# A change to a kernel

A Trainium2 kernel in raw Bass. Each change is traced through the code before it is run; then its result is given, and at the end why.

## The inputs

The reference program's inputs, by name, type and shape:

~~~text
L0_attn_x: float32 [4, 512, 128]
L0_attn_w_qkv: float32 [128, 384]
L0_attn_w_proj: float32 [128, 128]
L0_ffn_Wg: float32 [8, 128, 128]
L0_ffn_Wu: float32 [8, 128, 128]
L0_ffn_Wd: float32 [8, 128, 128]
L0_ffn_Wr: float32 [128, 8]
L0_ffn_temperature: float32 [1]
L1_attn_Wq: float32 [128, 128]
L1_attn_bq: float32 [128]
L1_attn_Wk: float32 [128, 128]
L1_attn_bk: float32 [128]
L1_attn_Wv: float32 [128, 128]
L1_attn_bv: float32 [128]
L1_attn_Wo: float32 [128, 128]
L1_attn_bo: float32 [128]
L1_ffn_router_w: float32 [32, 128]
L1_ffn_router_bias: float32 [32]
L1_ffn_gate_w: float32 [32, 128, 128]
L1_ffn_up_w: float32 [32, 128, 128]
L1_ffn_down_w: float32 [32, 128, 128]
L1_ffn_sgate_w: float32 [512, 128]
L1_ffn_sup_w: float32 [512, 128]
L1_ffn_sdown_w: float32 [128, 512]
~~~

## The kernel

This version passes the check below. Parts that the changes do not touch are left out, as marked.

~~~python
import math
from contextlib import ExitStack
import numpy as np
import concourse.bass as bass
from concourse import mybir
F32 = mybir.dt.float32
F32R = mybir.dt.float32r
U32 = mybir.dt.uint32
I32 = mybir.dt.int32
ALU = mybir.AluOpType
ACT = mybir.ActivationFunctionType
AX = mybir.AxisListType.X
P = 128
class Signal:
    def __init__(self, sem, step=1):
        self.sem, self.step, self.base = sem, step, 0
        self.inc = sem, step
    def __call__(self, n):
        return self.sem, self.base + n * self.step
    def ends(self, n):
        self.base += n * self.step
def build(nc, a, out):
    B, S, D = a["x"].shape
    T = B * S
    NT = T // P
    TB = S // P
    GW = 4 * P
    NG = T // GW
    PE, DVE, SCL, POOL, SP = nc.tensor, nc.vector, nc.scalar, nc.gpsimd, nc.sync
    with ExitStack() as ctx:
        def sb(name, shape, dt=F32, scope=ctx):
            return scope.enter_context(nc.sbuf_tensor(name, shape, dt))
        def signal(name, step=1):
            return Signal(ctx.enter_context(nc.semaphore(name)), step)
        banks = ctx.enter_context(nc.psum_tensor("banks", [P, 8, 512], F32))
        bank = [banks[:, n, :] for n in range(8)]
# ... lines 37 to 47 left out
        ones, before = sb("ones", [P, P]), sb("before", [P, P])
# ... lines 49 to 135 left out
        def DV(instruction):
            instruction.then_inc(*dve_chain.inc)
            links["dve"] += 1
            DVE.wait_ge(*dve_chain(links["dve"]))
        def PO(instruction):
            instruction.then_inc(*pool_chain.inc)
            links["pool"] += 1
            POOL.wait_ge(*pool_chain(links["pool"]))
        def keep_busy(n, b):
            for _ in range(n):
                PE.matmul(b[:, 0:3 * D], ident[:, :], wqkv[:, :], start=True, stop=True)
        def keep_warm(n, b):
            for _ in range(n):
                PE.matmul(b[:, 0:P], ident[:, :], ident[:, :], start=True, stop=True)
# ... lines 150 to 157 stand in the diff
                for t in ts:
                    last = DVE.bn_stats(out=stats[:, t, :], in_=x[:, t, :])
                DV(last)
                for t in ts:
# ... lines 162 to 164 left out
            def power(self, g):
                r = rstd[:, 4 * g:4 * g + 4]
                POOL.wait_ge(*var_ready(self.order[g] + 1))
                POOL.tensor_tensor(r, r, mhalf[:, 4 * g:4 * g + 4], ALU.pow).then_inc(*rstd_ready.inc)
            def normalise(self, g):
                DVE.wait_ge(*rstd_ready(self.order[g] + 1))
                if self.first:
                    DVE.wait_ge(*norms[self.first // NG - 1].transposed(g))
                for t in range(4 * g, 4 * g + 4):
# ... lines 174 to 181 stand in the diff
                    last = PE.transpose(bank[b][:, t * P:(t + 1) * P], xn[:, 4 * g + t, :], ident[:, :])
                last.then_inc(*xT_transposed.inc)
            def copy(self, g, b=6):
# ... lines 185 to 194 stand in the diff
                self.w = sb(f"w{name}", [P, 3, P], F32, scope)
                self.high, self.low = (sb(f"w_{n}{name}", [P, 2, P], F32R, scope) for n in ("high", "low"))
        kept = [Expert(f"{n}") for n in range(4)]
        sg = [sb(f"sg{p}", [P, GW]) for p in range(2)]
# ... lines 199 to 203 left out
        scaled_done, wtab_ready, sorted_low_ready = signal("scaled_done"), signal("wtab_ready"), signal("sorted_low_ready")
        gate_done, up_done, down_done = signal("gate_done"), signal("up_done"), signal("down_done")
        silu_done, hidden_done, added = signal("silu_done"), signal("hidden_done"), signal("added")
# ... lines 207 to 210 left out
        top = sb("top", [P, NT, 8])
# ... lines 212 to 214 left out
        class FFN0:
            E = 8
            PARTS = ((0, 1), (1, 2), (2, NG))
            @staticmethod
            def logits(g, norm):
                PE.wait_ge(*norm.ready(g))
# ... lines 221 to 236 left out
            def route(n):
# ... lines 238 to 240 left out
                total, none = (red[k][:, ids] for k in "ab")
# ... lines 242 to 282 left out
        NE, TOPK, SHARED = 32, 4, 4
        ROWS = P // 2
        PAIRS_OF_TILES = (T * TOPK // ROWS + NE) // 2
        QUADS = PAIRS_OF_TILES // 4
# ... lines 287 to 293 left out
        expert_rows = nc.dram_tensor("expert_rows", (TOPK * T + 4 * QUADS * P, D), F32, kind="Internal").ap()
# ... lines 295 to 300 left out
        class Routed:
            loaded = signal("routed_loaded", 16)
            w, scratch = sb("routed_w", [P, NE, 3 * P]), sb("routed_scratch", [P, 64 * P])
        routed = Routed()
        def parts_of(flat):
            taken = [0]
            def part(*shape):
                start = taken[0]
                taken[0] += math.prod(shape)
                piece = flat[:, start:taken[0]]
                return piece if len(shape) == 1 else piece.rearrange("p (a b) -> p a b", b=shape[1])
            return part
        mask_ready, rank_mm, rows_ready, dispatched = signal("mask_ready"), signal("rank_mm"), signal("rows_ready"), signal("dispatched", 16)
# ... lines 314 to 317 left out
        pair_mm, silu_ready, hr_ready, hrT_mm, hrT_ready = (signal(n) for n in ("pair_mm", "silu_ready", "hr_ready", "hrT_mm", "hrT_ready"))
        rows_mm, rows_out_ready = signal("rows_mm"), signal("rows_out_ready")
        back_loaded = [signal(f"back_loaded{g}", 16) for g in range(NG)]
        third_dispatched, last_dispatched = signal("third_dispatched", 16), signal("last_dispatched", 16)
        dispatched_of = [dispatched] * (NG - 2) + [third_dispatched, last_dispatched]
        pair_added, stored = signal("pair_added"), signal("stored", 16)
        shared_added, combined = signal("shared_added"), signal("combined")
        pe_register = [PE.alloc_register(f"pe_expert{n}") for n in range(8)]
        act_register = [SCL.alloc_register(f"act_expert{n}") for n in range(8)]
        act_row_register = [SCL.alloc_register(f"act_row{n}") for n in range(4)]
        sp_register = [SP.alloc_register(f"sp_row{n}") for n in range(16)]
        hot, product, mask = (r[n] for n in "bcd")
# ... lines 330 to 333 left out
        class Sorted:
            def __init__(self, name, scope, norm, splits, steps, ins, outs, following, output=None):
# ... lines 336 to 348 left out
                self.power, self.whole = own_sb("power", [P, 4, TOPK]), own_sb("whole", [P, 4, TOPK])
# ... lines 350 to 352 left out
            SOON = dict(variance=0, normalised=1, transposes=2, copy=3, logits=3, split=4, scores=4, top=4, hot=5, counted=5,
                        exp=5, rank=5, weights=6, rows=6, low=7)
            FIRST_TABLE = (1, 2, 3)
            SPREAD = dict(SOON, top=5, hot=6, counted=6, rank=6, weights=7, rows=7, low=9)
            def scalar_split(self, g):
                cols = slice(g * GW, (g + 1) * GW)
                SCL.wait_ge(*up_done(self.first // NG * (g + 1)))
                SCL.wait_ge(*self.norm.ready(g))
                SCL.copy(x_high[:, cols], xnT[:, cols]).then_inc(*x_high_ready.inc)
# ... lines 362 to 374 stand in the diff
                ts, ids = range(4 * g, 4 * g + 4), slice(4 * g, 4 * g + 4)
                self.norm.statistics(g, updated[g])
                yield "variance"
                self.norm.normalise(g)
                yield "normalised"
                power, whole = self.power[:, :, :], self.whole[:, :, :]
                logits = bank[7][:, 0:P].rearrange("p (t e) -> p t e", e=NE)
# ... lines 382 to 385 left out
                DVE.tensor_tensor(power, top[:, ids, 0:TOPK], top[:, ids, 0:1].broadcast_to([P, 4, TOPK]), ALU.subtract).then_inc(*route_exp_in.inc)
# ... lines 387 to 398 left out
                DVE.tensor_tensor(mask[:, ids, :], product4[:, :, 0, :], product4[:, :, 1, :], ALU.add).then_inc(*mask_ready.inc)
                DVE.wait_ge(*mask_ready(g + 1))
# ... lines 401 to 407 left out
                total = red["a"][:, ids]
# ... lines 409 to 418 left out
                rank = bank[7][:, P:2 * P].rearrange("p (t e) -> p t e", e=NE)
# ... lines 420 to 425 left out
            def vector_low(self, g):
                cols = slice(g * GW, (g + 1) * GW)
                DVE.wait_ge(*x_high_ready(self.splits + g + 1))
                DVE.tensor_tensor(x_low[:, cols], xnT[:, cols], x_high[:, cols], ALU.subtract).then_inc(*sorted_low_ready.inc)
# ... lines 430 to 440 left out
            def tensor_rank(self, g):
                PE.wait_ge(*mask_ready(g + 1))
                rank = bank[7][:, P:2 * P]
# ... lines 444 to 585 left out
            def vector_shared_add(self, g):
                xg = x[:, 4 * g:4 * g + 4, :]
# ... lines 588 to 603 left out
            def tensor_down(self, s, experts):
                g, e = divmod(s - self.first, SHARED)
                PE.wait_ge(*hidden_done(s + 1))
                if e == 0 and g > 1:
                    PE.wait_ge(*shared_added(g - 1))
# ... lines 609 to 616 left out
            def tiles(self, room):
# ... lines 618 to 626 left out
                back = [home.rearrange("p (t n d) -> p t n d", n=TOPK, d=D)
# ... lines 628 to 640 left out
                def quad(signal_of_quad, q):
                    return signal_of_quad(q + 1)
# ... lines 643 to 648 stand in the diff
                                     expert_rows[g * TOPK * GW:(g + 1) * TOPK * GW, :].rearrange("(t p n) d -> p t (n d)", p=P, n=TOPK)
                                     ).then_inc(*back_loaded[g].inc)
# ... lines 651 to 653 left out
                    SP.wait_ge(*table_ready(1))
                    load_rows(0)
                    SP.wait_ge(*room)
                    SP.wait_ge(*dispatched(4 * TOPK * (NG - 2)))
                    for q in range(QUADS):
                        if q == HALF_QUADS:
                            SP.wait_ge(*third_dispatched(4 * TOPK))
                        if q == FIRST_QUADS:
                            SP.wait_ge(*table_ready(2))
                            SP.wait_ge(*last_dispatched(4 * TOPK))
                        if q > 2:
                            SP.wait_ge(*quad(tT_mm, q - 3))
                            SP.wait_ge(*goal_ready(q - 2))
                        if q > 0 and q % 2 == 0:
                            load_rows(q)
                        for i in range(3 if q > 2 else 4):
                            for h in range(2):
                                row = SP.snap(sp_register[8 * h + 4 * (q % 2) + i], min_val=0, max_val=NE * T - ROWS)
                                SP.dma_start(tile[q % 3][ROWS * h:ROWS * h + ROWS, i, :], sorted_rows[bass.ds(row, ROWS), :]).then_inc(
# ... lines 673 to 675 left out
                    for p in range(6):
                        SP.wait_ge(*returned[p](4 * len(range(p, BACK_QUADS, 6))))
                    load_back(0)
                    load_back(1)
                    if self.output is not None:
                        for p in range(6):
                            SP.wait_ge(*returned[p](4 * len(range(p, THREE_QUADS, 6))))
                        load_back(2)
                        self.store(0)
                        self.store(1)
                    for p in range(6):
                        SP.wait_ge(*returned[p](4 * len(range(p, QUADS, 6))))
# ... lines 688 to 696 stand in the diff
                            self.following.power(0)
                        POOL.wait_ge(*goal_ready(q + 1))
# ... lines 699 to 702 left out
                def scalar_engine():
# ... lines 704 to 718 left out
                    def silu(q):
                        SCL.wait_ge(*quad(pair_mm, q))
                        if q == 0:
                            SCL.wait_ge(*hidden_done(self.now))
# ... lines 723 to 768 left out
                def vector_engine():
# ... lines 770 to 774 left out
                    def goals(q):
                        rows, js = tile[q % 3], slice(4 * q, 4 * q + 4)
# ... lines 777 to 831 left out
                    else:
                        self.vector_sum(0)
                        for s in late:
                            self.vector_shared(s)
                            g, e = divmod(s - self.first, SHARED)
                            if s == self.now:
                                self.vector_sum(1)
                            if g == 3 and e == 0:
# ... lines 840 to 847 stand in the diff
                    def transposes(q):
                        PE.wait_ge(*loaded(q))
                        for i in range(4):
                            last = PE.transpose(bank[q % 2][:, i * P:(i + 1) * P], tile[q % 3][:, i, 0:D], ident[:, :])
                        last.then_inc(*tT_mm.inc)
# ... lines 853 to 859 left out
                    def weights(q, i, h, cols):
# ... lines 861 to 863 left out
                    def gate_up_rows(q):
                        PE.wait_ge(*odd_ready(q + 1))
                        for i in range(4):
                            for h in range(2):
                                rows = slice(i * P + ROWS * h, i * P + ROWS * h + ROWS)
# ... lines 869 to 876 left out
                    def down_rows(q):
                        PE.wait_ge(*quad(hrT_ready, q))
                        for i in range(4):
                            for h in range(2):
                                rows = slice(i * P + ROWS * h, i * P + ROWS * h + ROWS)
# ... lines 882 to 887 left out
                    for n in range(QUADS):
# ... lines 889 to 891 left out
                        elif n:
                            PE.wait_ge(*shared_added(2))
# ... lines 894 to 917 left out
                sync_engine()
                pool_engine()
# ... lines 920 to 927 stand in the diff
                dispatched.ends(4 * TOPK * (NG - 2))
                third_dispatched.ends(4 * TOPK)
                last_dispatched.ends(4 * TOPK)
# ... lines 931 to 938 left out
                for s in back_loaded:
                    s.ends(1)
            def store(self, g):
                SP.wait_ge(*self.combined[g])
                SP.dma_start(self.output[:, 4 * g:4 * g + 4, :], x[:, 4 * g:4 * g + 4, :]).then_inc(*stored.inc)
# ... lines 944 to 979 stand in the diff
            for s in (gate_done, up_done, down_done, silu_done, hidden_done):
                s.ends(steps)
            for s in (w_high_ready, w_low_ready):
                s.ends(sum(loaded))
# ... lines 984 to 987 left out
        def load_experts(experts, source, n):
            for e, expert in enumerate(experts):
                SP.dma_start(expert.w[:, :, :], source[e:e + 1, :, :, :].rearrange("o p k n -> p (o k) n")).then_inc(*expert_loaded[n].inc)
        def high_part(expert, i):
            SCL.wait_ge(*expert_loaded[i // 4](4))
            SCL.copy(expert.high[:, :, :], expert.w[:, 0:2, :]).then_inc(*w_high_ready.inc)
        def low_part(expert, i, engine=POOL):
            engine.wait_ge(*w_high_ready(i + 1))
            engine.tensor_tensor(expert.low[:, :, :], expert.w[:, 0:2, :], expert.high[:, :, :], ALU.subtract).then_inc(*w_low_ready.inc)
        def ffn0(updated, outer, norm, srt=None, following=None):
# ... lines 998 to 1004 left out
            rows, STEPS = FFN0.E, NG * FFN0.E
# ... lines 1006 to 1024 left out
            def add(engine, s):
                g = s // rows
                xg = x[:, 4 * g:4 * g + 4, :]
# ... lines 1028 to 1031 left out
            def sync_engine():
# ... lines 1033 to 1039 left out
                if srt:
                    for c in range(8):
                        SP.dma_start(routed.w[:, 4 * c:4 * c + 4, :], a["ffn1_w"][4 + 4 * c:8 + 4 * c, :, :, :]
                                     .rearrange("e k c n -> k e (c n)")).then_inc(*routed.loaded.inc)
            def pool_engine():
                def low(g):
# ... lines 1046 to 1059 left out
                for s in range(POOL_ADDS):
# ... lines 1061 to 1067 left out
                    if srt and s == rows - 1:
                        srt.norm.power(0)
                    for g in range(NG - 1):
                        if following and s == rows * (g + 1) + 1:
# ... lines 1072 to 1079 stand in the diff
                norm.copy(0)
                SCL.wait_ge(*norm.ready(0))
                SCL.copy(x_high[:, 0:GW], xnT[:, 0:GW]).then_inc(*x_high_ready.inc)
# ... lines 1083 to 1090 left out
                def scale(s):
# ... lines 1092 to 1101 left out
                for s in range(now):
                    if s < STEPS:
                        SCL.wait_ge(*gate_done(s + 1))
                        if s > 1:
                            SCL.wait_ge(*hidden_done(s - 1))
# ... lines 1107 to 1127 left out
            def vector_engine():
                def split(g):
# ... lines 1130 to 1285 left out
        def attn0(updated, scope, norm):
# ... lines 1287 to 1517 left out
                def evict_k(b):
                    DVE.wait_ge(*k_mm(b + 1))
                    DVE.tensor_copy(kT[:, b * S:(b + 1) * S], bank[3 * (b % 2) + 1][:, :]).then_inc(*k_ready.inc)
# ... lines 1521 to 1651 left out
                def reciprocals(b):
                    DVE.wait_ge(*sv_mm(2 * b + 2))
                    DVE.reciprocal(R1[:, :], bank[2][:, 0:P]).then_inc(*total_ready.inc)
# ... lines 1655 to 1658 left out
                def residual(b):
                    xb = x[:, b * TB:(b + 1) * TB, :]
                    DVE.wait_ge(*pr_mm(b + 1))
                    DVE.tensor_tensor(xb, bank[2][:, :].rearrange("p (j d) -> p j d", d=D), xb, ALU.add).then_inc(*res_done.inc)
# ... lines 1663 to 1677 left out
            def tensor_engine():
# ... lines 1679 to 1743 left out
                def values3(q):
                    PE.wait_ge(*e3t_ready(4 * q + 2))
                    PE.wait_ge(*e3t_ready(4 * q + 3))
                    for j in range(TB):
                        for i in range(4 * q, 4 * q + 4):
                            b, k, rows = item(i)
# ... lines 1750 to 1778 left out
                def scores1(i):
# ... lines 1780 to 1788 left out
                    rows = slice(b * S + t * P, b * S + (t + 1) * P)
# ... lines 1790 to 1851 left out
                def output(b):
                    PE.wait_ge(*svT_ready(b + 1))
                    for j in range(TB):
                        last = PE.matmul(bank[2][:, j * P:(j + 1) * P], svT[b % 2][:, j * P:(j + 1) * P], wproj[:, :], start=True, stop=True)
                    last.then_inc(*pr_mm.inc)
# ... lines 1857 to 1865 left out
                for b in range(B + 1):
# ... lines 1867 to 1869 left out
                    def turned(n):
                        if TURNED[b][n]:
                            turn_maxima(*TURNED[b][n])
# ... lines 1873 to 1917 left out
        def attn1(earlier, outer, norm, srt):
# ... lines 1919 to 1921 left out
            NW = 2 * S // P - 1
            HALVES = [range(0, NW, 2), range(1, NW, 2)]
            WA = len(HALVES[0])
            SC = 1.0 / math.sqrt(8.0)
            Ew, EwT = ([own(f"{n}{h}", [P, len(HALVES[h]), P]) for h in range(2)] for n in ("Ew", "EwT"))
            mw, sw = own("mw", [P, B, NW]), own("sw", [P, B, NW])
            oT, qT, kT = zip(*([own(f"{n}{p}", [P, S]) for n in ("oT", "qT1", "kT1")] for p in range(2)))
            vw1 = own("vw1", [P, (NW + 1) * D])
# ... lines 1930 to 1952 stand in the diff
                    SCL.activation(qT[b % 2][:, :], bank[0][:, :], ACT.Identity, bias=bq1[:, 0:1], scale=SC).then_inc(*q_ready.inc)
                def evict_k(b):
                    SCL.wait_ge(*k_mm(b + 1))
                    SCL.activation(kT[b % 2][:, :], bank[1][:, :], ACT.Identity, bias=bk1[:, 0:1]).then_inc(*k_ready.inc)
                def evict_v(b, parts=(0, 1)):
                    for h, n in ((0, 4), (1, NW - 4)):
                        if h not in parts:
                            continue
                        SCL.wait_ge(*v_mm(2 * b + h + 1))
                        SCL.copy(vw[b % 2][:, 4 * h * D:(4 * h + n) * D], bank[2 + h][:, 0:n * P]).then_inc(*v_ready.inc)
                def exp(b, h):
                    SCL.wait_ge(*mw_ready(2 * b + h + 1))
                    if b > 0:
                        SCL.wait_ge(*ewT_mm(2 * b + h - 1))
                    for k in range(len(HALVES[h])):
                        w = WA * h + k
                        last = SCL.activation(Ew[h][:, k, :], bank[h][:, k * P:(k + 1) * P], ACT.Exp, bias=mw[:, b, w:w + 1],
                                              accum_out=sw[:, b, w:w + 1])
                    last.then_inc(*ew_ready.inc)
                def evict(b, h):
                    SCL.wait_ge(*ewT_mm(2 * b + h + 1))
                    if b > 0:
                        SCL.wait_ge(*ov_mm(2 * b + h - 1))
                    SCL.copy(EwT[h][:, :, :].rearrange("p w q -> p (w q)"), bank[2 + h][:, 0:len(HALVES[h]) * P]).then_inc(*ewT_ready.inc)
                def averages(b):
                    bo, o = bank[4 + b % 2], oT[b % 2]
                    SCL.wait_ge(*ov_mm(2 * b + 2))
                    if b > 1:
                        SCL.wait_ge(*res_done(b - 1))
                    SCL.activation(o[:, 0:64], bo[:, 0:64], ACT.Identity, bias=bv1[:, 0:1])
                    SCL.activation(o[:, 64:S - 64], bo[:, 64:S - 64], ACT.Identity, bias=bv1[:, 0:1], scale=0.5)
                    SCL.activation(o[:, S - 64:S], bo[:, S - 64:S], ACT.Identity, bias=bv1[:, 0:1]).then_inc(*oT_ready.inc)
                SCL.wait_ge(*bias_ready(1))
                SCL.activation(primed[:, :], off_center[:, :], ACT.Exp)
# ... lines 1987 to 2015 stand in the diff
                    srt.scalar_shared(s)
                    if s == LATE["copy"]:
                        srt.norm.copy(LAST)
# ... lines 2019 to 2022 left out
            def vector_engine():
                def maximum(b, h):
                    k = len(HALVES[h])
                    DVE.wait_ge(*sc_mm(2 * b + h + 1))
                    DVE.tensor_reduce(out=mw[:, b, WA * h:WA * h + k], in_=bank[h][:, 0:k * P].rearrange("p (w c) -> p w c", c=P),
                                      axis=AX, op=ALU.max, negate=True).then_inc(*mw_ready.inc)
                def scale(b, h):
                    k = len(HALVES[h])
                    total = sw[:, b, WA * h:WA * h + k]
                    DVE.wait_ge(*ew_ready(2 * b + h + 1))
                    DV(DVE.reciprocal(total, total))
                    DVE.tensor_tensor(Ew[h][:, :, :], Ew[h][:, :, :], total.unsqueeze(2).broadcast_to([P, k, P]), ALU.mult).then_inc(*ew_scaled.inc)
                def residual(b):
                    xs = x[:, b * TB:(b + 1) * TB, :]
                    DVE.wait_ge(*po_mm(b + 1))
                    DVE.tensor_tensor(xs, bank[6][:, :].rearrange("p (j d) -> p j d", d=D), xs, ALU.add).then_inc(*res_done.inc)
                pieces = [srt.vector_group(b, done) for b in range(B)]
                tables, srt.rest_of_vector = srt.vector_first_table(), srt.vector_rest_table()
                def routed_piece(b, piece):
                    assert next(pieces[b]) == piece
                def last_shared_add():
                    xg = x[:, 3 * TB:4 * TB, :]
# ... lines 2045 to 2092 stand in the diff
                    if g and e == 0:
                        srt.vector_shared_add(g - 1)
                    for piece in Sorted.VECTOR[1:]:
# ... lines 2096 to 2104 left out
            def tensor_engine():
# ... lines 2106 to 2108 left out
                def project_q(b):
                    PE.wait_ge(*norm.ready(b))
                    if b:
                        PE.wait_ge(*ew_ready(2 * b - 1))
                    PE.matmul(bank[0][:, :], wq1[:, :], columns(b), start=True, stop=True).then_inc(*q_mm.inc)
                def project_k(b):
                    if b:
                        PE.wait_ge(*ew_ready(2 * b))
                    PE.matmul(bank[1][:, :], wk1[:, :], columns(b), start=True, stop=True).then_inc(*k_mm.inc)
                def project_v(b, parts=(0, 1)):
# ... lines 2119 to 2127 left out
                def scores(b, h):
                    PE.wait_ge(*q_ready(b + 1))
                    PE.wait_ge(*k_ready(b + 1))
                    for k, w in enumerate(HALVES[h]):
                        win = slice(w * 64, w * 64 + P)
                        last = PE.matmul(bank[h][:, k * P:(k + 1) * P], qT[b % 2][:, win], kT[b % 2][:, win], start=True, stop=True)
# ... lines 2134 to 2140 stand in the diff
                def values(b, h):
                    bo = bank[4 + b % 2]
                    PE.wait_ge(*ewT_ready(2 * b + h + 1))
                    if b > 1:
                        PE.wait_ge(*oT_ready(b - 1))
                    for k, w in enumerate(HALVES[h]):
# ... lines 2147 to 2153 stand in the diff
                    PE.wait_ge(*bank6_free[b])
                    PE.matmul(bank[6][:, :], ones[:, :], bo1[:, :].unsqueeze(1).broadcast_to([P, TB, D]), start=True, stop=False,
# ... lines 2156 to 2161 left out
                def last_shared_down(e):
                    PE.wait_ge(*hidden_done(e + 1 - SHARED))
                    for j in range(4):
                        last = PE.matmul(bank[5][:, j * P:(j + 1) * P], hT[e % 2][:, j * P:(j + 1) * P], kept[e].w[:, 2, :],
                                         start=False, stop=e == j == SHARED - 1, skip_group_check=True)
                    last.then_inc(*down_done.inc)
                tables, srt.rest_of_tensor = srt.tensor_first_table(), srt.tensor_rest_table()
                PE.wait_ge(*silu_done(-1))
                project_q(0)
                PE.wait_ge(*silu_done(0))
# ... lines 2172 to 2214 stand in the diff
                        srt.tensor_gate_up(s + 1, kept)
                    if s == LATE["transposes"]:
                        srt.norm.transposes(LAST, 3)
# ... lines 2218 to 2244 left out
        with ExitStack() as scope:
            one = Sorted("0", scope, norms[3], NG, 32, 3, 9, norms[4])
            ffn0(updated, scope, norms[2], srt=one)
# ... lines 2248 to 2255 stand in the diff
    import concourse.bacc as _bacc
    from concourse import mybir as _mybir
# ... lines 2258 to 2260 left out
    rows = lambda w: w.reshape(4, P, w.shape[1])
# ... lines 2262 to 2283 left out
~~~

## The check

Each version is built for the chip and then run in the instruction-level simulator with its race detector on. The run must end, and the outputs must be finite and agree with the reference within bounds. A version can fail by a data race, a semaphore race, a deadlock, NaN or inf, wrong values, a read of memory that it has not written, or a refusal by the build. The simulator fills memory that was never written with NaN and refuses most reads of bytes that still belong to an earlier tile.

## Change 1, to the kernel above

~~~diff
--- before.py
+++ after.py
@@ -150,8 +150,9 @@
         var_ready, rstd_ready, xn_ready = signal("var_ready"), signal("rstd_ready"), signal("xn_ready")
         xT_transposed, xT_ready = signal("xT_transposed"), signal("xT_ready")
         class Norm:
-            def __init__(self, first, order=None):
+            def __init__(self, first, order=None, turn=None):
                 self.first, self.order = first, order or range(first, first + NG)
+                self.turn = turn or self.order
             def statistics(self, g, ready):
                 ts = range(4 * g, 4 * g + 4)
                 DVE.wait_ge(*ready)
@@ -174,8 +175,8 @@
                     last = DVE.tensor_scalar(xn[:, t, :], x[:, t, :], mv[:, t, 0:1], rstd[:, t:t + 1], ALU.subtract, ALU.mult)
                 last.then_inc(*xn_ready.inc)
             def transposes(self, g, meanwhile=0, b=6):
-                if self.order[g]:
-                    PE.wait_ge(*xT_ready(self.order[g]))
+                if self.turn[g]:
+                    PE.wait_ge(*xT_ready(self.turn[g]))
                 keep_busy(meanwhile, bank[6])
                 PE.wait_ge(*xn_ready(self.order[g] + 1))
                 for t in range(4):
@@ -185,10 +186,10 @@
                 SCL.wait_ge(*self.transposed(g))
                 SCL.copy(xnT[:, g * GW:(g + 1) * GW], bank[b][:, :]).then_inc(*xT_ready.inc)
             def transposed(self, g):
-                return xT_transposed(self.order[g] + 1)
+                return xT_transposed(self.turn[g] + 1)
             def ready(self, g):
-                return xT_ready(self.order[g] + 1)
-        norms = [Norm(NG * n) for n in range(4)] + [Norm(16, (16, 17, 19, 21)), Norm(20, (18, 20, 22, 23))]
+                return xT_ready(self.turn[g] + 1)
+        norms = [Norm(NG * n) for n in range(4)] + [Norm(16, (16, 17, 18, 20), (16, 17, 19, 20)), Norm(20, (19, 21, 22, 23), (18, 21, 22, 23))]
         x_high, x_low = sb("x_high", [P, T], F32R), sb("x_low", [P, T], F32R)
         class Expert:
             def __init__(self, name, scope=ctx):
@@ -362,13 +363,11 @@
             def scalar_exp(self, g):
                 SCL.wait_ge(*route_exp_in(self.ins + g + 1))
                 SCL.activation(self.power[:, :, :], self.power[:, :, :], ACT.Tanh, scale=0.5).then_inc(*route_exp_done.inc)
-            def pool_dispatch(self, g, power_after, other_after=(), other_norm=None):
+            def pool_dispatch(self, g, power_ahead_of):
                 POOL.wait_ge(*rows_ready(g + 1))
                 for i in range(4 * TOPK):
-                    if i == power_after and g < NG - 1:
-                        self.norm.power(g + 1)
-                    if i in other_after:
-                        other_norm.power(2 + other_after.index(i))
+                    if i in power_ahead_of:
+                        self.norm.power(power_ahead_of[i])
                     POOL.indirect_dma_start(sorted_rows, bass.IndirectOffsetOnAxis(self.row_of[:, g, i:i + 1], 0),
                                             rows_x[:, 4 * g + i // TOPK, :], None).then_inc(*dispatched_of[g].inc)
             def vector_group(self, g, updated):
@@ -643,6 +642,7 @@
                 def loaded(q):
                     return tile_loaded[q % 3](8 * (q // 3) + 8)
                 SPLIT_AT = 12
+                LAST_HALVES = (slice(0, 2), slice(2, 4))
                 def sync_engine():
                     def load_back(g):
                         SP.dma_start(back[g].rearrange("p t n d -> p t (n d)"),
@@ -688,9 +688,15 @@
                     SP.wait_ge(*quad(rows_mm, QUADS - 1))
                     if self.output is None:
                         load_back(2)
-                    load_back(3)
-                    if self.output is not None:
+                        load_back(3)
+                    else:
+                        rows = expert_rows[3 * TOPK * GW:4 * TOPK * GW, :].rearrange("(t p n) d -> p t (n d)", p=P, n=TOPK)
+                        for ts in LAST_HALVES:
+                            SP.dma_start(back[3][:, ts, :, :].rearrange("p t n d -> p t (n d)"), rows[:, ts, :]).then_inc(*back_loaded[3].inc)
                         self.store(2)
+                        for n, ts in enumerate(LAST_HALVES):
+                            SP.wait_ge(*combined(4 + n))
+                            SP.dma_start(self.output[:, 12 + ts.start:12 + ts.stop, :], x[:, 12 + ts.start:12 + ts.stop, :]).then_inc(*stored.inc)
                 def pool_engine():
                     for q in range(QUADS):
                         if self.following and q == NORM_AT:
@@ -840,8 +846,9 @@
                                 self.vector_shared_add(2)
                             if g == 3 and e == 1:
                                 self.vector_sum(2)
-                        self.vector_sum(3, shared_next=True)
                         self.vector_shared_add(3)
+                        for n, ts in enumerate(LAST_HALVES):
+                            self.vector_sum(3, ts, back_loaded[3](n + 1))
                 def tensor_engine():
                     PE.wait_ge(*table_ready(1))
                     PE.wait_ge(*routed.loaded(8))
@@ -920,8 +927,9 @@
                 scalar_engine()
                 vector_engine()
                 tensor_engine()
-                for s in (mask_ready, rank_mm, rows_ready, shared_added, combined, sorted_low_ready):
+                for s in (mask_ready, rank_mm, rows_ready, shared_added, sorted_low_ready):
                     s.ends(NG)
+                combined.ends(NG - 1)
                 pair_added.ends(2)
                 for s in (count_mm, tiles_ready, upto_mm, spread_ready, spread_mm, table_ready):
                     s.ends(2)
@@ -944,36 +952,36 @@
             def pool_pair(self, g):
                 POOL.wait_ge(*self.back_here[g])
                 POOL.tensor_tensor(self.pair[g], self.back[g][:, :, 2, :], self.back[g][:, :, 3, :], ALU.add).then_inc(*pair_added.inc)
-            def vector_sum(self, g, shared_next=False):
-                for _ in self.vector_sums(g, shared_next):
+            def pool_combine(self, g):
+                xg, b, pair = x[:, 4 * g:4 * g + 4, :], self.back[g], self.pair[g]
+                POOL.wait_ge(*self.back_here[g])
+                PO(POOL.tensor_tensor(pair, b[:, :, 2, :], b[:, :, 3, :], ALU.add))
+                PO(POOL.tensor_tensor(pair, b[:, :, 0, :], pair, ALU.add))
+                PO(POOL.tensor_tensor(pair, b[:, :, 1, :], pair, ALU.add))
+                POOL.wait_ge(*self.shared[g])
+                POOL.tensor_tensor(xg, pair, xg, ALU.add).then_inc(*pair_added.inc)
+                self.combined[g] = self.paired[g]
+            def vector_sum(self, g, ts=slice(0, 4), landed=None):
+                for _ in self.vector_sums(g, ts, landed):
                     pass
-            def vector_sums(self, g, shared_next=False):
-                xg, b = x[:, 4 * g:4 * g + 4, :], self.back[g]
-                DVE.wait_ge(*self.back_here[g])
-                if not shared_next:
-                    DVE.wait_ge(*self.shared[g])
-                half = routed.scratch[:, (36 + 8 * (g % 2)) * P:(44 + 8 * (g % 2)) * P].rearrange("p (t n d) -> p t n d", n=2, d=D)
+            def vector_sums(self, g, ts=slice(0, 4), landed=None):
+                xg, b = x[:, 4 * g + ts.start:4 * g + ts.stop, :], self.back[g][:, ts, :, :]
+                DVE.wait_ge(*(landed or self.back_here[g]))
+                DVE.wait_ge(*self.shared[g])
+                half = routed.scratch[:, (36 + 8 * (g % 2)) * P:(44 + 8 * (g % 2)) * P].rearrange("p (t n d) -> p t n d", n=2, d=D)[:, ts, :, :]
                 DV(DVE.tensor_tensor(half, b[:, :, 0:2, :], b[:, :, 2:4, :], ALU.add))
                 yield
                 DV(DVE.tensor_tensor(xg, half[:, :, 0, :], xg, ALU.add))
-                last = DVE.tensor_tensor(xg, half[:, :, 1, :], xg, ALU.add)
-                if shared_next:
-                    DV(last)
-                    self.combined[g] = self.shared[g]
-                else:
-                    last.then_inc(*combined.inc)
+                DVE.tensor_tensor(xg, half[:, :, 1, :], xg, ALU.add).then_inc(*combined.inc)
                 yield
             def vector_combine(self, g):
                 xg, b = x[:, 4 * g:4 * g + 4, :], self.back[g]
                 DVE.wait_ge(*self.back_here[g])
                 DVE.wait_ge(*self.shared[g])
                 DV(DVE.tensor_tensor(xg, b[:, :, 0, :], xg, ALU.add))
-                yield
                 DV(DVE.tensor_tensor(xg, b[:, :, 1, :], xg, ALU.add))
-                yield
                 DVE.wait_ge(*self.paired[g])
                 DVE.tensor_tensor(xg, self.pair[g], xg, ALU.add).then_inc(*combined.inc)
-                yield
         def stage_ends(splits, steps, loaded, ins, outs):
             for s in (x_high_ready, logits_done):
                 s.ends(splits)
@@ -1072,8 +1080,8 @@
                             following.power(g)
                 if srt:
                     POOL.wait_ge(*zeroed(NE))
-                    for g, transfers in enumerate((6, 4, 3, 0)):
-                        srt.pool_dispatch(g, transfers)
+                    for g, power_ahead_of in enumerate(({6: 1}, {4: 2}, {3: 3}, {})):
+                        srt.pool_dispatch(g, power_ahead_of)
             def scalar_engine():
                 if first:
                     SCL.activation(primed[:, :], off_center[:, :], ACT.Silu)
@@ -1930,23 +1938,26 @@
             own("returns", [P, 8 * P])
             vw = [own("vw0", [P, (NW + 1) * D]), vw1]
             sc_mm, mw_ready, ew_ready, ew_scaled = (signal(n) for n in ("sc_mm", "mw_ready", "ew_ready", "ew_scaled"))
+            sums_ready, ew_divided = signal("sums_ready"), signal("ew_divided")
             ewT_mm, ewT_ready, ov_mm, oT_ready, po_mm = (signal(n) for n in ("ewT_mm", "ewT_ready", "ov_mm", "oT_ready", "po_mm"))
             done = [res_done(b + 1) for b in range(B)]
             steps = 4 * SHARED
-            LATE = dict(normalised=1, transposes=2, copy=2, logits=3, split=3, scores=3, top=4, hot=4, counted=4, exp=4, rank=5,
-                        weights=5, rows=5, low=6)
+            LATE = dict(normalised=2, transposes=3, copy=3, logits=4, split=4, scores=4, top=5, hot=5, counted=5, exp=5, rank=6,
+                        weights=6, rows=6, low=7)
             FIRST_TABLE = (0, 1, 2)
             now = srt.now
             LAST = B - 1
             def pool_engine():
                 norm.power(1)
                 earlier.pool_pair(2)
+                earlier.pool_combine(3)
+                norm.power(2)
                 srt.norm.power(0)
-                earlier.pool_pair(3)
-                srt.pool_dispatch(0, 8, (3, 9), norm)
-                srt.pool_dispatch(1, 1)
-                srt.pool_dispatch(2, 1)
-                srt.pool_dispatch(3, 0)
+                norm.power(3)
+                srt.pool_dispatch(0, {6: 1})
+                srt.pool_dispatch(1, {2: 2, 12: 3})
+                srt.pool_dispatch(2, {})
+                srt.pool_dispatch(3, {})
             def scalar_engine():
                 def evict_q(b):
                     SCL.wait_ge(*q_mm(b + 1))
@@ -1987,29 +1998,52 @@
                 evict_q(0)
                 evict_k(0)
                 evict_v(0, (0,))
-                for b in range(B):
-                    if b:
-                        srt.norm.copy(b - 1)
+                def divide(b, h):
+                    SCL.wait_ge(*sums_ready(2 * b + h - 1))
+                    for k in range(len(HALVES[h])):
+                        w = WA * h + k
+                        last = SCL.mul(Ew[h][:, k, :], Ew[h][:, k, :], sw[:, b, w:w + 1])
+                    last.then_inc(*ew_divided.inc)
+                exp(0, 0)
+                exp(0, 1)
+                evict_v(0, (1,))
+                evict(0, 0)
+                evict(0, 1)
+                norm.copy(1)
+                averages(0)
+                SCL.wait_ge(*earlier.back_here[2])
+                evict_q(1)
+                evict_k(1)
+                evict_v(1)
+                srt.norm.copy(0)
+                exp(1, 0)
+                exp(1, 1)
+                srt.scalar_exp(0)
+                norm.copy(2)
+                divide(1, 0)
+                divide(1, 1)
+                evict_q(2)
+                evict(1, 0)
+                evict(1, 1)
+                srt.scalar_split(0)
+                averages(1)
+                evict_k(2)
+                evict_v(2)
+                norm.copy(3, 7)
+                for b in (2, 3):
                     exp(b, 0)
+                    srt.norm.copy(b - 1)
                     exp(b, 1)
-                    if b == 0:
-                        evict_v(0, (1,))
-                    if b:
-                        srt.scalar_exp(b - 1)
-                        srt.scalar_split(b - 1)
-                        if b == 2:
-                            norm.copy(3)
+                    divide(b, 0)
+                    srt.scalar_exp(b - 1)
+                    divide(b, 1)
+                    if b < LAST:
+                        evict_q(b + 1)
                     evict(b, 0)
                     evict(b, 1)
-                    if b == 0:
-                        norm.copy(1)
+                    srt.scalar_split(b - 1)
                     averages(b)
-                    if b == 0:
-                        SCL.wait_ge(*earlier.back_here[2])
-                    if b == 1:
-                        norm.copy(2, 7)
                     if b < LAST:
-                        evict_q(b + 1)
                         evict_k(b + 1)
                         evict_v(b + 1)
                 for s in range(now):
@@ -2045,48 +2079,45 @@
                     DVE.wait_ge(*down_done(0))
                     DVE.scalar_tensor_tensor(out=xg, in0=bank[5][:, :].rearrange("p (j d) -> p j d", d=D), scalar=0.5,
                                              in1=xg, op0=ALU.mult, op1=ALU.add).then_inc(*shared_added.inc)
-                third, fourth = earlier.vector_combine(2), earlier.vector_combine(3)
+                def reciprocals(b, h):
+                    total = sw[:, b, WA * h:WA * h + len(HALVES[h])]
+                    DVE.wait_ge(*ew_ready(2 * b + h + 1))
+                    DVE.reciprocal(total, total).then_inc(*sums_ready.inc)
                 norm.normalise(1)
                 maximum(0, 0)
                 maximum(0, 1)
                 scale(0, 0)
                 scale(0, 1)
                 last_shared_add()
-                for b in range(B):
-                    if b:
-                        maximum(b, 0)
-                        maximum(b, 1)
-                        if b == 1:
-                            next(third)
-                        elif b == 2:
-                            norm.normalise(3)
-                        for piece in ("scores", "top"):
-                            routed_piece(b - 1, piece)
-                        if b > 1:
-                            scale(b, 0)
-                            scale(b, 1)
-                        for piece in ("hot", "counted", "weights", "rows"):
-                            routed_piece(b - 1, piece)
-                        if b == 1:
-                            scale(b, 0)
-                            scale(b, 1)
-                            next(third)
-                            norm.statistics(2, earlier.combined[2])
-                            for _ in fourth:
-                                pass
-                            norm.normalise(2)
+                earlier.vector_combine(2)
+                norm.statistics(2, earlier.combined[2])
+                residual(0)
+                routed_piece(0, "variance")
+                norm.normalise(2)
+                routed_piece(0, "normalised")
+                maximum(1, 0)
+                maximum(1, 1)
+                norm.statistics(3, earlier.combined[3])
+                routed_piece(0, "scores")
+                reciprocals(1, 0)
+                reciprocals(1, 1)
+                for piece in ("top", "hot", "counted", "weights", "rows"):
+                    routed_piece(0, piece)
+                norm.normalise(3)
+                residual(1)
+                routed_piece(1, "variance")
+                for b in (2, 3):
+                    maximum(b, 0)
+                    maximum(b, 1)
+                    routed_piece(b - 1, "normalised")
+                    srt.vector_low(b - 2)
+                    reciprocals(b, 0)
+                    reciprocals(b, 1)
+                    for piece in ("scores", "top", "hot", "counted", "weights", "rows"):
+                        routed_piece(b - 1, piece)
                     residual(b)
                     routed_piece(b, "variance")
-                    if b == 0:
-                        next(third)
-                    elif b == 1:
-                        norm.statistics(3, earlier.combined[3])
-                    if b > 1:
-                        srt.vector_low(b - 1)
-                    if b < LAST:
-                        routed_piece(b, "normalised")
-                    if b == 1:
-                        srt.vector_low(0)
+                srt.vector_low(2)
                 for s in range(now):
                     srt.vector_shared(s)
                     g, e = divmod(s, SHARED)
@@ -2134,7 +2165,7 @@
                     last.then_inc(*sc_mm.inc)
                 def turned(b, h):
                     PE.wait_ge(*v_ready(2 * b + 2))
-                    PE.wait_ge(*ew_scaled(2 * b + h + 1))
+                    PE.wait_ge(*(ew_divided(2 * b + h - 1) if b else ew_scaled(h + 1)))
                     for k in range(len(HALVES[h])):
                         last = PE.transpose(bank[2 + h][:, k * P:(k + 1) * P], Ew[h][:, k, :], ident[:, :])
                     last.then_inc(*ewT_mm.inc)
@@ -2147,7 +2178,7 @@
                         last = PE.matmul(bo[:, w * 64:w * 64 + P], vw[b % 2][:, w * D:(w + 1) * D], EwT[h][:, k, :],
                                          start=(h == k == 0), stop=(h == 1 and k == NW - WA - 1), skip_group_check=True)
                     last.then_inc(*ov_mm.inc)
-                bank6_free = (norm.ready(1), srt.norm.ready(0), norm.ready(3), srt.norm.ready(2))
+                bank6_free = (norm.ready(1), norm.ready(2), srt.norm.ready(1), srt.norm.ready(2))
                 def output(b):
                     if b == 0:
                         PE.wait_ge(*bias_ready(1))
@@ -2172,43 +2203,50 @@
                 project_k(0)
                 PE.wait_ge(*hidden_done(-1))
                 project_v(0, (0,))
-                for b in range(B):
+                scores(0, 0)
+                scores(0, 1)
+                norm.transposes(1)
+                PE.wait_ge(*hidden_done(0))
+                project_v(0, (1,))
+                last_shared_down(2)
+                last_shared_down(3)
+                turned(0, 0)
+                turned(0, 1)
+                values(0, 0)
+                values(0, 1)
+                output(0)
+                project_q(1)
+                project_k(1)
+                project_v(1)
+                for b in range(1, B):
                     scores(b, 0)
                     scores(b, 1)
-                    if b == 0:
-                        norm.transposes(1)
-                        PE.wait_ge(*hidden_done(0))
-                        project_v(0, (1,))
-                        last_shared_down(2)
-                        last_shared_down(3)
-                    else:
-                        srt.norm.transposes(b - 1)
-                        srt.tensor_logits(b - 1)
-                        if b == 2:
-                            norm.transposes(3)
-                        keep_busy(2, bank[5 - b % 2])
+                    srt.norm.transposes(b - 1)
+                    if b == 2:
+                        PE.wait_ge(*norm.ready(3))
+                    srt.tensor_logits(b - 1)
+                    if b == 1:
+                        norm.transposes(2)
+                    keep_busy(2, bank[5 - b % 2])
+                    if b < LAST:
+                        project_q(b + 1)
+                    turned(b, 0)
                     if b == 1:
                         srt.tensor_rank(0)
                         PE.wait_ge(*earlier.shared[3])
-                    turned(b, 0)
                     turned(b, 1)
                     values(b, 0)
-                    values(b, 1)
                     if b > 1:
                         srt.tensor_rank(b - 1)
-                    if b == 1:
-                        output(1)
-                        norm.transposes(2, 0, 7)
-                        project_q(2)
-                    else:
-                        if 0 < b < LAST:
-                            project_q(b + 1)
-                        output(b)
-                    if b == 0:
-                        project_q(1)
+                    values(b, 1)
                     if b < LAST:
                         project_k(b + 1)
+                    output(b)
+                    if b < LAST:
                         project_v(b + 1)
+                    if b == 1:
+                        PE.wait_ge(*rows_ready(1))
+                        norm.transposes(3, 0, 7)
                 srt.tensor_gate_up(0, kept)
                 for s in range(now):
                     if s < now - 1:
@@ -2248,8 +2286,7 @@
         with ExitStack() as scope:
             two = Sorted("1", scope, norms[5], 0, 0, 0, 0, None, out.rearrange("b (t p) d -> p (b t) d", p=P))
             attn1(one, scope, norms[4], two)
-        two.store(3)
-        SP.wait_ge(*stored(NG))
+        SP.wait_ge(*stored(NG + 1))
 _X = "x wqkv wproj Wr temp WrT rbias Wq Wk Wv Wo bq bk bv bo ffn0_w ffn1_w".split()
 def kernel(**inputs):
     import numpy as _np
~~~

### Trace

1. Hunks in order.
- Norm gains `turn`: `order` counts var/rstd/xn, and `turn` counts xT_transposed/xT_ready. The tuples for norms[4] and norms[5] change.
- pool_dispatch takes a dict mapping transfer index to norm group.
- sync_engine of tiles: with an output, group 3 of `back` loads as two DMAs on back_loaded[3], and x group 3 is stored as two DMAs on combined(4) and combined(5).
- vector_engine of tiles: vector_shared_add(3), then two half sums.
- `combined.ends(NG - 1)`.
- New pool_combine; vector_sums takes `ts, landed`; vector_combine is no longer a generator.
- ffn0's dispatch dicts.
- attn1: LATE; Pool, Scalar, Vector and Tensor orders; new sums_ready and ew_divided; `divide` on ScalarE; turned, bank6_free.
- Final wait is `stored(NG + 1)`.

2. Norm counts. VectorE order in attn1: normalise(1)=17, statistics(2)=18, srt variance 0=19, statistics(3)=20, then srt 21, 22, 23. Pool powers run 17, 18, 19, 20, then srt 1 at `{6: 1}`, and 2 and 3 in dispatch 1: also 21, 22, 23. The normalise order is 17, 18, 19, 20, 21 and up. These match (16,17,18,20) and (19,21,22,23). PE transposes run norm 1=17, srt 0=18, norm 2=19, norm 3=20, srt 1=21, 22, 23; the ScalarE copies follow the same order. This matches `turn`. Closed.

3. Does attn1 deadlock at b=0 and 1? `normalise(2)` needs power(2), which follows pool_combine(3). That waits back_here[3] and shared[3], and the shared add is `last_shared_add()`, earlier on VectorE. PE `srt.norm.transposes(0)` needs xn_ready(20), from "normalised" before maximum(1,0). ScalarE copies srt 0 before exp(1,0), and PE issues those transposes after scores(1,*), which need only evict_q(1) and evict_k(1), both earlier on ScalarE. `srt.scalar_exp(0)` needs "scores", issued before reciprocals, and `divide(1, 0)` needs sums_ready(1), from the reciprocals right after. `norm.copy(3, 7)` needs PE past `PE.wait_ge(*rows_ready(1))`; rows 0 on VectorE needs rank(0), earlier on PE, and scalar_exp(0), earlier on ScalarE. No cycle.

4. A later trip, b=2. exp(2,0) needs maximum(2,0), after residual(1) and variance 1. residual(1) needs output(1), already issued on PE. srt.copy(1) needs normalised(1), hence power(1) at transfer 6 of dispatch 0, hence rows_ready(1) and variance 1. VectorE then waits ew_ready(5) and (6); exp(2,1) follows copy(1), whose transposes need normalised(1) and `norm.copy(3, 7)`, which is earlier on ScalarE. divide(2,0) waits sums_ready(3) and turned(2,0) waits ew_divided(3). At b=3 the counts are 5 and 6. Power 3 at transfer 12 of dispatch 1 needs variance 3, which needs power 2 at transfer 2, earlier. No cycle.

5. PSUM banks. Bank 6: srt.transposes(0) waits xn_ready(20), after residual(0) read bank 6; transposes(2) waits xT_ready(19); output(1) waits norm.ready(2); srt.transposes(1) waits xn_ready(22), after residual(1). Outputs 2 and 3 wait srt ready(1) and (2). Bank 7: transposes(3) follows rows_ready(1), and logits(1) follow `PE.wait_ge(*norm.ready(3))`. keep_busy at b=1 hits bank 4: averages(0) precedes evict_q(1), which scores(1) waited for. At b=2, bank 5: averages(1) precedes evict_k(2). Bank 5 before values(1): `earlier.shared[3]` is waited. Closed.

6. `divide` operands: Ew in SBUF, scale `sw[:, b, w:w + 1]` as [P,1]. The Trainium skill (ScalarE: Activation LUTs) lists multiplication and per-partition scale operands. VectorE waits ew_ready(2b+h+1) before writing the reciprocals, and ScalarE waits sums_ready, so Ew and sw are ordered. `turned` waits ew_divided(2b+h-1): 1, 2 for b=1 and 5, 6 for b=3. Good.

7. pool_combine chains three adds with PO, all in SBUF, then adds x after shared[3]. pair_added gets two increments, and `pair_added.ends(2)` holds. statistics(3) waits earlier.combined[3], which becomes paired[3] if pool_engine is emitted before vector_engine; the calls are left out.

8. `combined`: the first Sorted gives increments for groups 0, 1, 2, so base 3. The second gives three, then two halves: combined(4) and combined(5). The sync waits `combined(4 + n)` agree. `stored`: stores 0, 1, 2 and two halves make 5 = NG + 1. Agreed.

9. back_loaded[3] has step 16. The first Sorted loads once and `s.ends(1)` makes the base 16. In the second:
`for ts in LAST_HALVES: SP.dma_start(back[3][:, ts, ...], rows[:, ts, :]).then_inc(*back_loaded[3].inc)`
No wait stands between the two issues, so both are in flight on one semaphore. VectorE waits `back_loaded[3](n + 1)`: for n=0 value 32, for n=1 value 48.

10. Does value 32 mean that the first half landed? The Trainium skill (DMA: Bandwidth & Descriptors) says a DMA's 16 counts come from engines that finish independently, and that with two DMAs in flight on one semaphore an intermediate wait can be filled by the later DMA's early completions. It also says that being on one queue does not order completion. So 32 can be met by, say, 10 counts of the first and 6 of the second. VectorE then reads `b[:, :, 0:2, :]` of ts 0:2 with some partitions not landed. Does a later line restore order? `DVE.wait_ge(*self.shared[g])` is about the shared experts only; nothing else waits for that DMA before the add.

11. Is this shape present elsewhere? The printed waits take totals: `dispatched(4 * TOPK * (NG - 2))` with third_dispatched and last_dispatched as separate semaphores, `expert_loaded[i // 4](4)`, `routed.loaded(8)`, `tile_loaded[q % 3](8 * (q // 3) + 8)` per slot. Only the new half wait accepts a partial count with a second transfer outstanding. The n=1 wait at 48 is a full total and sound.

12. Weighing. The attn1 reordering closes in steps 2 to 6. The fault is in the last group's two loads: the wait at 32 can be met by increments of either DMA. It is structural on every schedule, since SP issues both with nothing between. The stale read of `back[3]` is its consequence. The forecast is a semaphore race.

Verdict before the run: it fails with a semaphore race (chance of passing: 7 in 100).

### Result

The version failed with a semaphore race.

~~~text
SemaphoreRace: DVE (I-15896) waits for semaphore $168 back_loaded3 >= 32, which can be met by SP (I-13956) (incremented it to 32) and also by SP (I-13957) (incremented it to 48): on hardware the wait may pass after either.
~~~

## Trying a fix

Step 10 found it: DVE's wait on back_loaded3 at 32 needs base 16 plus the first half's 16. SP's I-13956 and I-13957 load the two halves with no wait between them, so increments of I-13957 can fill that count. Each half needs its own semaphore.

~~~diff
--- before.py
+++ after.py
@@ -320,4 +320,5 @@
         rows_mm, rows_out_ready = signal("rows_mm"), signal("rows_out_ready")
         back_loaded = [signal(f"back_loaded{g}", 16) for g in range(NG)]
+        last_half_loaded = signal("last_half_loaded", 16)
         third_dispatched, last_dispatched = signal("third_dispatched", 16), signal("last_dispatched", 16)
         dispatched_of = [dispatched] * (NG - 2) + [third_dispatched, last_dispatched]
@@ -644,4 +645,5 @@
                 SPLIT_AT = 12
                 LAST_HALVES = (slice(0, 2), slice(2, 4))
+                LAST_LOADED = (back_loaded[3], last_half_loaded)
                 def sync_engine():
                     def load_back(g):
@@ -692,6 +694,6 @@
                     else:
                         rows = expert_rows[3 * TOPK * GW:4 * TOPK * GW, :].rearrange("(t p n) d -> p t (n d)", p=P, n=TOPK)
-                        for ts in LAST_HALVES:
-                            SP.dma_start(back[3][:, ts, :, :].rearrange("p t n d -> p t (n d)"), rows[:, ts, :]).then_inc(*back_loaded[3].inc)
+                        for ts, landed in zip(LAST_HALVES, LAST_LOADED):
+                            SP.dma_start(back[3][:, ts, :, :].rearrange("p t n d -> p t (n d)"), rows[:, ts, :]).then_inc(*landed.inc)
                         self.store(2)
                         for n, ts in enumerate(LAST_HALVES):
@@ -849,5 +851,5 @@
                         self.vector_shared_add(3)
                         for n, ts in enumerate(LAST_HALVES):
-                            self.vector_sum(3, ts, back_loaded[3](n + 1))
+                            self.vector_sum(3, ts, LAST_LOADED[n](1))
                 def tensor_engine():
                     PE.wait_ge(*table_ready(1))
~~~

The first wait stays at 32 on back_loaded3, now reached by one DMA alone. The second waits for 16 on last_half_loaded, whose base is 0 because only the version with an output uses it. `s.ends(1)` now counts both uses of back_loaded3 correctly. One more semaphore is taken, which should fit. A fault in the reordered attn1 or in left-out lines could still show, but the printed counts agree. Chance of passing: 85 in 100.

The patched version passed the check.

The diff gives each half's load a semaphore of its own, and the run shows that the race is gone and that no second fault appears in the simulator; the patched version was not run on a chip. The sentence "Each half needs its own semaphore" is too strict: a wait on SP for the first half's full count before the second load is issued would also remove the race. The patch cures the fault, and both half loads may still be in flight together. It gives up none of the change and costs one semaphore. The printed lines show no other place to mend.

## Why change 1 failed

The Trainium skill's page on DMA gives the rule: a DMA's 16 counts come from engines that finish independently, and two DMAs in flight on one semaphore can fill each other's count. Before the change, one `load_back(3)` loaded the whole group, so no second half load could fill the count; the line that sets `back_here[3]`, which VectorE waited for, is left out.

A chip could give wrong values too: the page reports stale partitions seen on trn2 in one test program with this pattern, and here VectorE could add stale `back[3]` rows into `x`, which is stored. A run of this kernel on a chip: not run.

The trace in hindsight. Steps 9 and 10 decided it. Step 11 is false in "The printed waits take totals": `returned[p](4 * len(range(p, BACK_QUADS, 6)))` and the `THREE_QUADS` wait precede the full `QUADS` wait on the same semaphores. Its "Only the new half wait accepts a partial count with a second transfer outstanding" was therefore unproved, since the lines that issue those transfers are left out. Step 7 rested on left-out calls for the order in which `paired[3]` is taken. The patched version keeps the attn1 reordering, `pool_combine` and the `combined` and `stored` counts and passes, which settles those doubts for the simulator.

To carry over. When a wait takes only part of the count that several DMAs give one semaphore, as when one DMA is split into pieces, check that every DMA it does not count is ordered after the wait or after the completion of the DMAs it counts. Where that does not hold, give the DMAs separate semaphores, or wait for the full count of all of them.
